# A change to a kernel

A Trainium2 kernel in raw Bass. Each change is traced through the code before it is run; then its result is given, and at the end why.

## The inputs

From the reference program:

~~~python
kernel_name = 'mk_seq_preln_d1_jaxref_r4_9e2440'
~~~

The reference program's inputs, by name, type and shape:

~~~text
L0_attn_x: float32 [2, 1024, 512]
L0_attn_wq: float32 [512, 512]
L0_attn_wk: float32 [512, 128]
L0_attn_wv: float32 [512, 128]
L0_attn_wo: float32 [512, 512]
L0_ffn_gate_W_packed: int32 [4096, 256]
L0_ffn_gate_scales: float32 [4096, 16]
L0_ffn_up_W_packed: int32 [4096, 256]
L0_ffn_up_scales: float32 [4096, 16]
L0_ffn_down_W_packed: int32 [512, 2048]
L0_ffn_down_scales: float32 [512, 128]
~~~

## The kernel

This version passes the check below. Parts that the changes do not touch are left out, as marked.

~~~python
from contextlib import ExitStack
import concourse.bass as bass
import numpy as np
from concourse import mybir
F32 = mybir.dt.float32
F32R = mybir.dt.float32r
BF16 = mybir.dt.bfloat16
FP8 = mybir.dt.float8e5
I32 = mybir.dt.int32
U32 = mybir.dt.uint32
ALU = mybir.AluOpType
ACT = mybir.ActivationFunctionType
AX_X = mybir.AxisListType.X
P = 128
B, T, D = 2, 1024, 512
HEADS, KV_HEADS, HD = 16, 4, 32
REP = HEADS // KV_HEADS
KV = KV_HEADS * HD
MLP, QBLOCK = 4096, 32
TILES = B * T // P
QT_TILES = T // P
DC = D // P
BANK = 512
EPS = 1e-5
MASKED = -1e30
VW = 2 * HD + 1
GELU_C, GELU_A = 0.7978845608028654, 0.044715
GROUP = 2 * P
GROUPS = MLP // GROUP
CHUNKS = B * T // BANK
WORDS = D // 2 * GROUP // P
CODE_SCALE = float(2 ** 14)
class Slots:
    def __init__(self, count, period, first, lag, lead=0):
        self.count, self.period, self.first, self.lag, self.lead = count, period, first, lag, lead
    def run(self, eng, emit):
        loops = (self.count - self.first) // self.period
        for j in range(-self.lead, self.first):
            emit(0, j)
        with eng.Fori(0, loops) as k:
            for j in range(self.first, self.first + self.period):
                emit(k, j)
        for j in range(self.first, self.count + self.lag - loops * self.period):
            emit(loops, j)
    def live(self, k, j):
        return not isinstance(k, int) or 0 <= self.period * k + j < self.count
def wait(eng, sem, value):
    if not isinstance(value, int) or value > 0:
        eng.wait_ge(sem, value)
def block_kernel(nc, x_in, wq_in, wk_in, wv_in, wo_in, rope_in, codes_in, scales_in, out):
    with ExitStack() as ctx:
        def sem(name):
            return ctx.enter_context(nc.semaphore(name))
        def in_scope(scope):
            return lambda name, cols, dt=F32: scope.enter_context(nc.sbuf_tensor(name, [P, cols], dt))
        sb = in_scope(ctx)
        x_res = sb("x_res", TILES * D)
        ident = sb("ident", P)
        ident_r = sb("ident_r", P, F32R)
# ... lines 60 to 70 left out
        neg_part = [sb(f"neg_part{r}", REP * 2) for r in range(2)]
        neg_max = sb("neg_max", REP)
        max_parts = [sb(f"max_parts{r}", REP * 2, F32R) for r in range(4)]
        inv_sum = [sb(f"inv_sum{r}", REP) for r in range(2)]
        with ExitStack() as scope_c:
            sb = in_scope(scope_c)
            q_nat = sb("q_nat", KV_HEADS * TILES * P)
# ... lines 78 to 80 left out
            with ExitStack() as scope_ab:
                sb = in_scope(scope_ab)
                v_parts = sb("v_parts", KV_HEADS * TILES * VW, F32R)
                k_stack = sb("k_stack", KV_HEADS * TILES * P, F32R)
                with ExitStack() as scope_a:
                    sb = in_scope(scope_a)
                    W = D + 2 * KV
# ... lines 88 to 96 left out
                k_blocks = sb("k_blocks", T, F32R)
                v_blocks = sb("v_blocks", QT_TILES * VW, F32R)
                probs = [sb(f"probs{r}", BANK) for r in range(4)]
                probs_hi = [sb(f"probs_hi{r}", BANK, F32R) for r in range(4)]
                probs_lo = [sb(f"probs_lo{r}", BANK, F32R) for r in range(4)]
                out_t = [sb(f"out_t{r}", BANK) for r in range(2)]
                part_hi = [sb(f"part_hi{r}", P) for r in range(2)]
                part_lo = [sb(f"part_lo{r}", P) for r in range(2)]
                q_parts = [sb(f"q_parts{r}", REP * 4 * HD, F32R) for r in range(2)]
                q_stack = [sb(f"q_stack{r}", REP * P, F32R) for r in range(QT_TILES)]
            with ExitStack() as scope_d:
                sb = in_scope(scope_d)
                xt_hi = sb("xt_hi", DC * B * T, F32R)
                xt_lo = sb("xt_lo", DC * B * T, F32R)
                wg_hi, wg_lo = [None, None], [None, None]
# ... lines 112 to 118 left out
        sb = in_scope(ctx)
# ... lines 120 to 124 left out
        psum = ctx.enter_context(nc.psum_tensor("psum", [P, 8 * BANK], F32))
        def bank(n, cols=BANK, at=0):
            return psum[:, n * BANK + at:n * BANK + at + cols]
        x_in_dma = [sem("x_in_dma0"), sem("x_in_dma1")]
        w_dma, rope_dma, wo_dma = sem("w_dma"), sem("rope_dma"), sem("wo_dma")
        consts = sem("consts")
# ... lines 131 to 136 left out
        b_q_hi, b_q_parts, b_qt_ps, b_qt_sb = sem("b_q_hi"), sem("b_q_parts"), sem("b_qt_ps"), sem("b_qt_sb")
        b_by_query, b_part_max, b_max, b_max_hi, b_max_parts, b_mt_ps, b_mt_sb = (sem("b_" + n) for n in (
            "by_query", "part_max", "max", "max_hi", "max_parts", "mt_ps", "mt_sb"))
        b_by_key, b_exp, b_pv = sem("b_by_key"), sem("b_exp"), sem("b_pv")
        b_hi = [sem("b_hi_even"), sem("b_hi_odd")]
        b_lo = [sem("b_lo_even"), sem("b_lo_odd")]
        b_k_dma, b_v_dma = ([sem(f"b_{n}_dma{half}") for half in range(2)] for n in "kv")
        b_out_sb, b_out_ps, b_inv, b_scaled, b_out = (sem("b_" + n) for n in (
            "out_sb", "out_ps", "inv", "scaled", "out"))
        c_attn, c_at_ps, c_at_hi, c_at_lo, c_proj, c_x, c_stats, c_mean, c_veps, c_rstd, c_xn, c_xt_ps, c_xt_hi, \
            c_xt_lo = (sem("c_" + n) for n in ("attn", "at_ps", "at_hi", "at_lo", "proj", "x", "stats", "mean",
                                               "veps", "rstd", "xn", "xt_ps", "xt_hi", "xt_lo"))
        codes_dma, scales_dma = sem("codes_dma"), sem("scales_dma")
# ... lines 150 to 153 left out
        out_dma = sem("out_dma")
        waits_of_pool, waits_of_dve = sem("waits_of_pool"), sem("waits_of_dve")
        passed = {}
        def wait_apart(eng, sem, value):
            wait(eng, sem, value)
            if not isinstance(value, int):
                eng.sem_inc(passed[eng.engine])
        def f32(ap):
            return ap.bitcast(F32)
        def by_g(ap, cols):
            return ap.rearrange("p (g c) -> p g c", g=KV_HEADS, c=cols)
        w_raw = q_nat[:, 0:DC * W]
        wo_raw = [t[:] for t in (*xn, *attn)]
        A = Slots(TILES, period=4, first=6, lag=4)
        def v_part(t, part):
            return by_g(v_parts[:], TILES * VW)[:, :, bass.ds(t * VW + part * HD, HD)]
        def x_tile(t):
            return x_res[:, bass.ds(t * D, D)]
        PAIR_CHUNKS = QT_TILES * (QT_TILES + 1) // 2
        UNITS = KV_HEADS * B * QT_TILES
        BS = Slots(KV_HEADS * B * PAIR_CHUNKS, period=PAIR_CHUNKS, first=10, lag=8, lead=25)
        LEAD_PARTS, LEAD_QUERIES, LEAD_QUERIES_SB = 24, 22, 21
        LEAD_BY_QUERY, LEAD_MAXIMA, LEAD_MAXIMA_SB = 14, 5, 4
        assert (LEAD_QUERIES - LEAD_MAXIMA) % PAIR_CHUNKS not in {
            (a * (a + 1) - b * (b + 1)) // 2 % PAIR_CHUNKS for a in range(QT_TILES) for b in range(QT_TILES)}
        FIRST_CHUNK = [i * (i + 1) // 2 for i in range(QT_TILES + 1)]
        def chunk(k, j):
            c = j % PAIR_CHUNKS
            i = max(i for i in range(QT_TILES) if FIRST_CHUNK[i] <= c)
            pair = k + j // PAIR_CHUNKS
            return pair, i, c - FIRST_CHUNK[i], QT_TILES * pair + i, PAIR_CHUNKS * k + j
        def unit_at(k, j):
            if not BS.live(k, j):
                return None
            pair, i, kb, u, _ = chunk(k, j)
            return (pair, i, u) if kb == 0 else None
        def units_before(k, j):
            if isinstance(k, int):
                j = min(j, PAIR_CHUNKS * (UNITS // QT_TILES - k))
                if PAIR_CHUNKS * k + j <= 0:
                    return 0
            return chunk(k, j - 1)[3] + 1
        def n_parts(i):
            return -(-(i + 1) * P // BANK)
        def pieces_of(i):
            out = []
            for c in range(n_parts(i)):
                keys = min((i + 1) * P - c * BANK, BANK)
                heads = min(REP, BANK // keys)
                out += [(range(h, h + heads), c, c * BANK, keys) for h in range(0, REP, heads)]
            return out
        PIECES_BEFORE = [sum(len(pieces_of(a)) for a in range(i)) for i in range(QT_TILES + 1)]
        def wo_part(k, j):
            return j + 8 if isinstance(k, int) and k == 0 and -8 <= j < DC - 8 else None
        def pieces_at(k, j):
            if not BS.live(k, j):
                return None, [], False
            pair, i, kb, u, _ = chunk(k, j)
            p = [(PIECES_BEFORE[-1] * pair + n, n % 2, *rest) for n, rest in enumerate(pieces_of(i), PIECES_BEFORE[i])]
            return (pair, i, u), p[len(p) * kb // (i + 1):len(p) * (kb + 1) // (i + 1)], kb == i
        C = Slots(TILES, period=2, first=6, lag=4)
        GROUP_ITEMS = CHUNKS * 2
        DS = Slots(GROUPS * GROUP_ITEMS, period=2 * GROUP_ITEMS, first=GROUP_ITEMS, lag=2)
        PIECE_AT = {2: 0, 4: 1, 6: 2}
        def piece(k, j):
            if j % GROUP_ITEMS in PIECE_AT and DS.live(k, j + GROUP_ITEMS):
                m = PIECE_AT[j % GROUP_ITEMS]
                g = j // GROUP_ITEMS + 1
                return m, g % 2, 6 * k + 3 * g + m
            return None
        def columns(buf, m):
            return buf[:, m * 2 * WORDS:(m + 1) * 2 * WORDS]
        CONSTS_A = 15
        def half_count(k, j):
            return PAIR_CHUNKS // 2 * k + j // 2 + 1
        block = ctx.enter_context(nc.Block())
        @block.sync
        def _(sp):
# ... lines 232 to 239 left out
            for c in range(DC):
                sp.dma_start(wo_raw[c], wo_in[c * P:(c + 1) * P, :]).then_inc(wo_dma, 16)
            sp.wait_ge(b_out, KV_HEADS * TILES)
            sp.wait_ge(wo_lo_done, DC)
            def load_group(g):
                sp.dma_start(codes[:], codes_in[bass.ds(g, 1), :, :].rearrange("g p w -> (g p) w")
                             ).then_inc(codes_dma, 16)
                sp.dma_start(scales[:], scales_in[bass.ds(g, 1), :, :].rearrange("g s w -> (g s) w").unsqueeze(1)
                             .broadcast_to([P // 16, 16, 3 * WORDS])).then_inc(scales_dma, 16)
# ... lines 249 to 259 left out
        def _(pool):
            passed[pool.engine] = waits_of_pool
            pool.memset(minus_half[:], -0.5).then_inc(consts, 1)
            pool.memset(ident[:], 0.0).then_inc(consts, 1)
            pool.memset(ident_bf[:], 0.0).then_inc(consts, 1)
            pool.memset(causal[:], 0.0).then_inc(consts, 1)
            pool.memset(causal_t[:], 0.0).then_inc(consts, 1)
            for r in range(2):
                first = by_g(k_parts[r][:], P)[:, :, 0:HD]
                pool.memset(f32(first), 0.0).then_inc(consts, 1)
            pool.wait_ge(consts, 7)
            for r in range(2):
                pool.memset(f32(by_g(k_parts[r][:], P)[:, :, 0:2]), 1.0).then_inc(consts, 1)
            v_ones = v_parts[:].rearrange("p (b c) -> p b c", c=VW)[:, :, VW - 1:VW]
            pool.memset(f32(v_ones), 1.0).then_inc(consts, 1)
            for m in (ident[:], ident_bf[:]):
                pool.affine_select(out=m, in_=m, compare_op=ALU.not_equal, fill=1.0, base=0,
                                   pattern=[[-1, P]], channel_multiplier=1).then_inc(consts, 1)
            pool.affine_select(out=causal[:], in_=causal[:], compare_op=ALU.is_ge, fill=MASKED, base=0,
                               pattern=[[-1, P]], channel_multiplier=1).then_inc(consts, 1)
            causal_t3 = causal_t[:].rearrange("p (h q) -> p h q", h=REP)
            pool.affine_select(out=causal_t3, in_=causal_t3, compare_op=ALU.is_ge, fill=MASKED, base=0,
                               pattern=[[0, REP], [1, P]], channel_multiplier=-1).then_inc(consts, 1)
            pool.wait_ge(consts, CONSTS_A - 1)
            pool.tensor_copy(ident_r[:], ident[:]).then_inc(consts, 1)
            def inverse_deviation(t, r, mean_sem, veps_sem, rstd_sem):
                wait_apart(pool, mean_sem, t + 1)
                pool.tensor_scalar(var_eps[:, r:r + 1], mean_var[:, 2 * r + 1:2 * r + 2], EPS, None,
                                   ALU.add).then_inc(veps_sem, 1)
                pool.wait_ge(veps_sem, t + 1)
                pool.tensor_tensor(rstd[:, r:r + 1], var_eps[:, r:r + 1], minus_half[:],
                                   ALU.pow).then_inc(rstd_sem, 1)
            def slot_a(k, j):
# ... lines 293 to 295 left out
                if A.live(k, j - 3):
# ... lines 297 to 314 left out
                    twice = k_nat[r][:].rearrange("p (g d) -> p g d", d=HD).unsqueeze(2).broadcast_to(
                        [P, KV_HEADS, 2, HD])
                    pool.tensor_copy(slots[:, :, 1:3, :], twice).then_inc(a_k_hi, 1)
                    pool.wait_ge(a_k_hi, t + 1)
                    pool.tensor_tensor(slots[:, :, 3, :], k_in, f32(slots[:, :, 1, :]),
                                       ALU.subtract).then_inc(a_k_parts, 1)
            A.run(pool, slot_a)
            pool.wait_ge(a_kt_sb, TILES)
            for r in range(2):
                pool.memset(f32(q_parts[r][:].rearrange("p (h c) -> p h c", h=REP)[:, :, 0:HD]), 0.0).then_inc(consts, 1)
            pool.wait_ge(consts, CONSTS_A + 2)
            def query_parts(pair, i, u):
                wait_apart(pool, b_qt_ps, u - 1)
                slots = q_parts[i % 2][:].rearrange("p (h s d) -> p h s d", h=REP, s=4)
                q_in = q_nat[:, bass.ds(u * P, P)].rearrange("p (h d) -> p h d", h=REP)
                pool.tensor_copy(slots[:, :, 1::2, :], q_in.unsqueeze(2).broadcast_to([P, REP, 2, HD])
                                 ).then_inc(b_q_hi, 1)
                wait_apart(pool, b_q_hi, u + 1)
                pool.tensor_tensor(slots[:, :, 2, :], q_in, f32(slots[:, :, 1, :]),
                                   ALU.subtract).then_inc(b_q_parts, 1)
            def load_blocks(pair, half):
                for dst, src, cols, done in ((k_blocks, k_stack, P, b_k_dma), (v_blocks, v_parts, VW, b_v_dma)):
                    n = QT_TILES // 2 * cols
                    pool.dma_start(dst[:, half * n:(half + 1) * n],
                                   src[:, bass.ds((2 * pair + half) * n, n)]).then_inc(done[half], 16)
            pool.wait_ge(a_rope, TILES)
            for half in range(2):
                load_blocks(0, half)
            def slot_b(k, j):
                if unit := unit_at(k, j + LEAD_PARTS):
                    query_parts(*unit)
                if BS.live(k, j - 1) and j % 2 == 1:
                    r = (j - 1) % 4
                    n = PAIR_CHUNKS * k + j - 1
                    pool.wait_ge(b_hi[0], half_count(k, j - 1))
                    pool.tensor_tensor(probs_lo[r][:], probs[r][:], f32(probs_hi[r][:]),
                                       ALU.subtract).then_inc(b_lo[0], 1)
                if BS.live(k, j - 4) and BS.live(k, j - 4 + PAIR_CHUNKS):
                    pair, i, kb, u, n = chunk(k, j - 4)
                    half = kb // (QT_TILES // 2)
                    if i == QT_TILES - 1 and kb % (QT_TILES // 2) == QT_TILES // 2 - 1:
                        pool.wait_ge(b_pv, n + 1)
                        load_blocks(pair + 1, half)
                if BS.live(k, j - 8):
                    pair, i, kb, u, n = chunk(k, j - 8)
                    if kb == i:
                        wait_apart(pool, b_scaled, u + 1)
                        pool.tensor_tensor(q_nat[:, bass.ds(u * P, P)], part_hi[i % 2][:], part_lo[i % 2][:],
                                           ALU.add).then_inc(b_out, 1)
            BS.run(pool, slot_b)
            pool.wait_ge(b_out, KV_HEADS * TILES)
            def weights_low(m, buf, n):
                pool.wait_ge(d_w_hi, n + 1)
                pool.tensor_tensor(columns(wg_lo[buf], m), w_full[:], f32(columns(wg_hi[buf], m)),
                                   ALU.subtract).then_inc(d_w_lo, 1)
            for m in range(3):
                weights_low(m, 0, m)
            def slot_c(k, j):
                t = 2 * k + j
                if C.live(k, j):
                    wait_apart(pool, c_at_ps, t - 1)
                    pool.tensor_copy(by_g(attn[j % 2][:], P),
                                     q_nat[:].rearrange("p (g c) -> p g c", g=KV_HEADS)[:, :, bass.ds(t * P, P)]
                                     ).then_inc(c_attn, 1)
                if C.live(k, j - 2):
                    inverse_deviation(t - 2, j % 2, c_mean, c_veps, c_rstd)
            C.run(pool, slot_c)
            def slot_d(k, j):
                s = DS.period * k + j
                if p := piece(k, j):
                    weights_low(*p)
                if DS.live(k, j):
                    pool.wait_ge(d_y_hi, s + 1)
                    pool.tensor_tensor(act_lo[j % 4][:], y_buf[j % 2][:], f32(act_hi[j % 4][:]),
                                       ALU.subtract).then_inc(d_y_lo, 1)
            DS.run(pool, slot_d)
        @block.scalar
        def _(act):
            w3 = w_raw.rearrange("p (c n) -> p c n", c=DC)
            for src, at, n in ((wq_in, 0, D), (wk_in, D, KV), (wv_in, D + KV, KV)):
                act.dma_start(w3[:, :, at:at + n], src.rearrange("(c p) n -> p c n", p=P)).then_inc(w_dma, 16)
            for b in range(B):
                act.dma_start(rope[:].rearrange("p (b n c) -> p b n c", b=B, n=QT_TILES)[:, b],
# ... lines 398 to 419 left out
            A.run(act, slot_a)
            def queries_out(pair, i, u):
                act.wait_ge(b_qt_ps, u + 1)
                act.activation(q_stack[i][:], bank(5), ACT.Copy).then_inc(b_qt_sb, 1)
            def maxima_out(pair, i, u):
                act.wait_ge(b_mt_ps, u + 1)
                act.activation(q_stack[i][0:2, :], psum[0:2, 5 * BANK:6 * BANK], ACT.Copy).then_inc(b_mt_sb, 1)
            def slot_b(k, j):
                if (c := wo_part(k, j)) is not None:
                    act.wait_ge(wo_dma, 16 * DC)
                    act.activation(wo_hi[:, c * D:(c + 1) * D], wo_raw[c], ACT.Copy).then_inc(wo_hi_done, 1)
                if unit := unit_at(k, j + LEAD_MAXIMA_SB):
                    maxima_out(*unit)
                if unit := unit_at(k, j + LEAD_QUERIES_SB):
                    queries_out(*unit)
                if BS.live(k, j):
                    pair, i, kb, u, n = chunk(k, j)
                    act.wait_ge(b_by_key, n + 1)
                    wait(act, b_pv, n - 3)
                    act.activation(probs[j % 4][:], bank(2 + j % 2), ACT.Exp).then_inc(b_exp, 1)
                    if j % 2 == 0:
                        act.wait_ge(b_exp, n + 1)
                        act.activation(probs_hi[j % 4][:], probs[j % 4][:], ACT.Copy).then_inc(b_hi[0], 1)
                if BS.live(k, j - 4):
                    pair, i, kb, u, n = chunk(k, j - 4)
                    if kb == i:
                        act.wait_ge(b_pv, n + 1)
                        wait(act, b_out_ps, u - 1)
                        act.activation(out_t[i % 2][0:VW, :], bank(4 + 3 * (i % 2))[0:VW, :],
                                       ACT.Copy).then_inc(b_out_sb, 1)
            BS.run(act, slot_b)
            def weights_high(m, buf, n):
                act.wait_ge(d_w, n + 1)
                act.activation(columns(wg_hi[buf], m), w_full[:], ACT.Copy).then_inc(d_w_hi, 1)
            for m in range(3):
                weights_high(m, 0, m)
            def slot_c(k, j):
                t = 2 * k + j
                if C.live(k, j - 1):
                    r = (j - 1) % 2
                    act.wait_ge(c_at_ps, t)
                    wait(act, c_proj, t - 2)
                    act.activation(lhs_hi[r][:], bank(r), ACT.Copy).then_inc(c_at_hi, 1)
                if C.live(k, j - 4):
                    act.wait_ge(c_xt_ps, t - 3)
                    act.activation(xt_hi[:].rearrange("p (c t) -> p c t", c=DC)[:, :, bass.ds((t - 4) * P, P)],
                                   bank(4 + j % 2).rearrange("p (c t) -> p c t", c=DC),
                                   ACT.Copy).then_inc(c_xt_hi, 1)
            C.run(act, slot_c)
            def slot_d(k, j):
# ... lines 470 to 477 left out
                if p := piece(k, j):
                    wait(act, d_down, DS.period * k + j // GROUP_ITEMS * GROUP_ITEMS)
                    weights_high(*p)
                if DS.live(k, j):
# ... lines 482 to 486 left out
        def _(dve):
            passed[dve.engine] = waits_of_dve
            def moments(t, r, r4, stats_sem, mean_sem):
                st = stats[:, 6 * r:6 * r + 6]
                dve.bn_stats(st, x_tile(t)).then_inc(stats_sem, 1)
                wait_apart(dve, stats_sem, t + 1)
                dve.bn_aggr(mean_var[:, 2 * r4:2 * r4 + 2], st).then_inc(mean_sem, 1)
            def normalise(t, r, r4, xn_sem):
                dve.tensor_scalar(xn[r][:], x_tile(t), mean_var[:, 2 * r4:2 * r4 + 1], rstd[:, r4:r4 + 1],
                                  ALU.subtract, ALU.mult).then_inc(xn_sem, 1)
            def slot_a(k, j):
# ... lines 498 to 509 left out
                if A.live(k, j - 3):
# ... lines 511 to 515 left out
                    for i, (at, n) in enumerate(((0, HEADS), (D, KV_HEADS))):
                        for which, dst in enumerate((by_cos[r], by_sin[r])):
                            table = rope[:, bass.ds((t - 3) * 4 * HD + (2 * i + which) * HD, HD)]
                            last = dve.tensor_tensor(
                                dst[:, at:at + n * HD].rearrange("p (h d) -> p h d", d=HD),
                                qk_raw[r][:, at:at + n * HD].rearrange("p (h d) -> p h d", d=HD),
                                table.unsqueeze(1).broadcast_to([P, n, HD]), ALU.mult)
                    last.then_inc(a_rope, 1)
                if A.live(k, j - 1):
                    r = (j - 1) % 2
                    dve.wait_ge(a_xt_hi, t)
                    dve.tensor_tensor(lhs_lo[r][:], bank(r), f32(lhs_hi[r][:]), ALU.subtract).then_inc(a_xt_lo, 1)
            A.run(dve, slot_a)
            def row_maxima(unit, its_pieces, last):
                pair, i, u = unit
                for n, r, heads, c, at, keys in its_pieces:
                    dve.wait_ge(b_by_query, n + 1)
                    dve.tensor_reduce(
                        neg_part[i % 2][:].rearrange("p (h c) -> p h c", h=REP)[:, heads.start:heads.stop, c],
                        bank(r, len(heads) * keys).rearrange("p (h k) -> p h k", h=len(heads)), axis=AX_X,
                        op=ALU.max, negate=True).then_inc(b_part_max, 1)
                if last:
                    dve.wait_ge(b_part_max, its_pieces[-1][0] + 1)
                    each = neg_part[i % 2][:].rearrange("p (h c) -> p h c", h=REP)[:, :, 0:n_parts(i)]
                    dve.tensor_reduce(neg_max[:], each, axis=AX_X, op=ALU.min).then_inc(b_max, 1)
                    dve.wait_ge(b_max, u + 1)
                    wait(dve, b_mt_ps, u - 3)
                    both = max_parts[i % 4][:].rearrange("p (h s) -> p h s", h=REP)
                    dve.tensor_copy(both[:, :, 0], neg_max[:]).then_inc(b_max_hi, 1)
                    dve.wait_ge(b_max_hi, u + 1)
                    dve.tensor_tensor(both[:, :, 1], neg_max[:], f32(both[:, :, 0]),
                                      ALU.subtract).then_inc(b_max_parts, 1)
            def slot_b(k, j):
                if (c := wo_part(k, j)) is not None:
                    part = slice(c * D, (c + 1) * D)
                    dve.wait_ge(wo_hi_done, c + 1)
                    dve.tensor_tensor(wo_lo[:, part], wo_raw[c], f32(wo_hi[:, part]),
                                      ALU.subtract).then_inc(wo_lo_done, 1)
                unit, its_pieces, last = pieces_at(k, j + LEAD_BY_QUERY)
                if unit:
                    row_maxima(unit, its_pieces, last)
                if BS.live(k, j - 1) and j % 2 == 0:
                    r = (j - 1) % 4
                    dve.wait_ge(b_exp, PAIR_CHUNKS * k + j)
                    dve.tensor_copy(probs_hi[r][:], probs[r][:]).then_inc(b_hi[1], 1)
                    dve.wait_ge(b_hi[1], half_count(k, j - 1))
                    dve.tensor_tensor(probs_lo[r][:], probs[r][:], f32(probs_hi[r][:]),
                                      ALU.subtract).then_inc(b_lo[1], 1)
                if BS.live(k, j - 7):
                    pair, i, kb, u, n = chunk(k, j - 7)
                    if kb == i:
                        out3 = bank(6, REP * VW).rearrange("p (h c) -> p h c", h=REP)
                        inv = inv_sum[i % 2]
                        dve.wait_ge(b_out_ps, u + 1)
                        dve.reciprocal(inv[:], out3[:, :, VW - 1]).then_inc(b_inv, 1)
                        dve.wait_ge(b_inv, u + 1)
                        wait(dve, b_out, u - 1)
                        inv3 = inv[:].unsqueeze(2).broadcast_to([P, REP, HD])
                        for dst, at in ((part_hi, 0), (part_lo, HD)):
                            last = dve.tensor_tensor(dst[i % 2][:].rearrange("p (h d) -> p h d", h=REP),
                                                     out3[:, :, at:at + HD], inv3, ALU.mult)
                        last.then_inc(b_scaled, 1)
            BS.run(dve, slot_b)
            def unpack(m, n, group_count):
                if m == 0:
                    dve.wait_ge(codes_dma, group_count)
# ... lines 582 to 597 left out
                for nibble in range(2):
                    last = dve.scalar_tensor_tensor(w_full[:, nibble * WORDS:(nibble + 1) * WORDS],
                                                    value[:, 2 * nibble, :], CODE_SCALE,
                                                    scales[:, m * WORDS:(m + 1) * WORDS], ALU.mult, ALU.mult)
                last.then_inc(d_w, 1)
            for m in range(3):
                unpack(m, m, 16)
# ... lines 605 to 649 left out
        def _(pe):
            pe.wait_ge(consts, CONSTS_A)
            pe.wait_ge(w_lo_done, 1)
            def split_product(dst, lhs, rhs, first=True, last=True, n=DC):
                for c in range(n):
                    for q, (a, b) in enumerate(((0, 0), (0, 1), (1, 0))):
                        mm = pe.matmul(dst, lhs(a, c), rhs(b, c), start=first and c == 0 and q == 0,
                                       stop=last and c == n - 1 and q == 2)
                return mm
            def slot_a(k, j):
                t = A.period * k + j
                if A.live(k, j - 1):
# ... lines 662 to 664 left out
                    for c in range(DC):
                        tr = pe.transpose(bank(r, P, c * P), xn[r][:, c * P:(c + 1) * P], ident[:])
                    tr.then_inc(a_xt_ps, 1)
                if A.live(k, j - 2):
                    r = j % 2
# ... lines 670 to 673 left out
                    for dst, at, n in ((bank(2 + 2 * r), 0, D), (bank(3 + 2 * r, 2 * KV), D, 2 * KV)):
                        mm = split_product(
                            dst, lambda a, c: (lhs_hi, lhs_lo)[a][r][:, c * P:(c + 1) * P],
                            lambda b, c: (w_hi, w_lo)[b][:, c * W + at:c * W + at + n])
                    mm.then_inc(a_qkv_ps, 1)
                if A.live(k, j - 4):
                    r = j % 2
                    pe.wait_ge(a_k_parts, t - 3)
                    wait(pe, a_kt_sb, t - 5)
                    for g in range(KV_HEADS):
                        tr = pe.transpose(bank(6 + r, P, g * P), f32(k_parts[r][:, g * P:(g + 1) * P]), ident[:])
                    tr.then_inc(a_kt_ps, 1)
            A.run(pe, slot_a)
            pe.wait_ge(a_kt_sb, TILES)
            def queries(pair, i, u, maxima_before):
                pe.wait_ge(b_q_parts, u + 1)
                wait(pe, b_qt_sb, u)
                wait(pe, b_mt_sb, maxima_before)
                for h in range(REP):
                    tr = pe.transpose(bank(5, P, h * P), f32(q_parts[i % 2][:, h * P:(h + 1) * P]), ident[:])
                tr.then_inc(b_qt_ps, 1)
            def maxima(pair, i, u, queries_before):
                pe.wait_ge(b_max_parts, u + 1)
                wait(pe, b_qt_sb, queries_before)
                wait(pe, b_mt_sb, u)
                for h in range(REP):
                    tr = pe.matmul(psum[0:2, 5 * BANK + h * P:5 * BANK + (h + 1) * P],
                                   max_parts[i % 4][:, 2 * h:2 * h + 2], ident_r[:], start=True, stop=True)
                tr.then_inc(b_mt_ps, 1)
            def scores_by_query(unit, its_pieces):
                pair, i, u = unit
                for n, r, heads, c, at, keys in its_pieces:
                    pe.wait_ge(b_qt_sb, u + 1)
                    wait(pe, b_part_max, n - 1)
                    diagonal = at + keys == (i + 1) * P
                    for place, h in enumerate(heads):
                        mm = pe.matmul(bank(r, keys, place * keys), q_stack[i][:, h * P:(h + 1) * P],
                                       k_stack[:, bass.ds(pair * T + at, keys)], start=True, stop=not diagonal)
                        if diagonal:
                            mm = pe.matmul(bank(r, P, (place + 1) * keys - P), ident_bf[:], causal[:],
                                           start=False, stop=True)
                    mm.then_inc(b_by_query, 1)
            def slot_b(k, j):
                if unit := unit_at(k, j + LEAD_MAXIMA):
                    maxima(*unit, units_before(k, j + LEAD_QUERIES))
                if unit := unit_at(k, j + LEAD_QUERIES):
                    queries(*unit, units_before(k, j + LEAD_MAXIMA))
                if BS.live(k, j):
                    pair, i, kb, u, n = chunk(k, j)
                    if kb == 0:
                        pe.wait_ge(b_mt_sb, u + 1)
                    if kb == i:
                        pe.wait_ge(b_k_dma[kb // (QT_TILES // 2)], 16 * (pair + 1))
                    wait(pe, b_exp, n - 1)
                    mm = pe.matmul(bank(2 + j % 2), k_blocks[:, kb * P:(kb + 1) * P], q_stack[i][:],
                                   start=True, stop=kb != i)
                    if kb == i:
                        mm = pe.matmul(bank(2 + j % 2), ident_bf[:], causal_t[:], start=False, stop=True)
                    mm.then_inc(b_by_key, 1)
                unit, its_pieces, _ = pieces_at(k, j + LEAD_BY_QUERY)
                if unit:
                    scores_by_query(unit, its_pieces)
                if BS.live(k, j - 3):
                    pair, i, kb, u, n = chunk(k, j - 3)
                    if kb == 0:
                        wait(pe, b_out_sb, u - 1)
                    if kb == i:
                        pe.wait_ge(b_v_dma[kb // (QT_TILES // 2)], 16 * (pair + 1))
                    r = (j - 3) % 4
                    pe.wait_ge(b_lo[r % 2], half_count(k, j - 3))
                    for q, part in enumerate((probs_hi, probs_lo)):
                        mm = pe.matmul(bank(4 + 3 * (i % 2))[0:VW, :], v_blocks[:, kb * VW:(kb + 1) * VW], part[r][:],
                                       start=kb == 0 and q == 0, stop=kb == i and q == 1)
                    mm.then_inc(b_pv, 1)
                if BS.live(k, j - 6):
                    pair, i, kb, u, n = chunk(k, j - 6)
                    if kb == i:
                        pe.wait_ge(b_out_sb, u + 1)
                        wait(pe, b_scaled, u)
                        for h in range(REP):
                            tr = pe.transpose(bank(6, VW, h * VW), out_t[i % 2][0:VW, h * P:(h + 1) * P],
                                              ident[0:VW, 0:VW])
                        tr.then_inc(b_out_ps, 1)
            BS.run(pe, slot_b)
            pe.wait_ge(wo_lo_done, DC)
            pe.wait_ge(b_out, KV_HEADS * TILES)
            def slot_c(k, j):
                t = 2 * k + j
                if C.live(k, j - 1):
# ... lines 763 to 765 left out
                    for c in range(DC):
                        tr = pe.transpose(bank(r, P, c * P), attn[r][:, c * P:(c + 1) * P], ident[:])
                    tr.then_inc(c_at_ps, 1)
                if C.live(k, j - 2):
                    r = j % 2
# ... lines 771 to 773 left out
                    mm = split_product(bank(2 + r), lambda a, c: (lhs_hi, lhs_lo)[a][r][:, c * P:(c + 1) * P],
                                       lambda b, c: (wo_hi, wo_lo)[b][:, c * D:(c + 1) * D])
                    mm.then_inc(c_proj, 1)
                if C.live(k, j - 4):
                    r = j % 2
                    pe.wait_ge(c_xn, t - 3)
                    wait(pe, c_xt_lo, t - 5)
                    for c in range(DC):
                        half, parity = c // 2, c % 2
                        tr = pe.transpose(bank(4 + r, P, c * P),
                                          xn[r][:, half * 2 * P + parity:(half + 1) * 2 * P:2], ident[:])
                    tr.then_inc(c_xt_ps, 1)
            C.run(pe, slot_c)
            pe.wait_ge(c_xt_lo, TILES)
            def slot_d(k, j):
                s = DS.period * k + j
                if DS.live(k, j):
                    g, chunk, half = j // GROUP_ITEMS, j // 2 % CHUNKS, j % 2
                    wait(pe, d_y, s - 1)
                    for m, done in ((0, d_gate), (1, d_up)):
                        if j % GROUP_ITEMS == 0:
                            pe.wait_ge(d_w_lo, 6 * k + 3 * g + m + 1)
                        split_product(
# ... lines 797 to 800 left out
                            lambda b, c: (xt_hi, xt_lo)[b][:, c * B * T + chunk * BANK:
                                                           c * B * T + (chunk + 1) * BANK]).then_inc(done, 1)
                if DS.live(k, j - 2):
                    i = j - 2
# ... lines 805 to 818 left out
def rope_tables():
    freqs = (1.0 / np.float32(10000.0) ** (np.arange(0, HD, 2, dtype=np.float32) / np.float32(HD))).astype(np.float32)
    angle = np.arange(T, dtype=np.float32)[:, None] * freqs[None, :]
    cos, sin = np.cos(angle), np.sin(angle)
    q = np.concatenate([cos, cos, sin, -sin], axis=1)
    return np.concatenate([q, q / np.float32(np.sqrt(HD))], axis=1).astype(np.float32)
def kernel(**inputs):
# ... lines 826 to 828 left out
    pair, blocks = P, GROUP // QBLOCK
# ... lines 830 to 844 left out
    args = [nc.dram_tensor(f"in_{n}", v.shape, mybir.dt.from_np(v.dtype), kind="ExternalInput").ap()
            for n, v in arrays.items()]
    out = nc.dram_tensor("out", (B * T, D), F32, kind="ExternalOutput").ap()
# ... lines 848 to 851 left out
~~~

## The check

Each version is built for the chip and then run in the instruction-level simulator with its race detector on. The run must end, and the outputs must be finite and agree with the reference within bounds. A version can fail by a data race, a semaphore race, a deadlock, NaN or inf, wrong values, a read of memory that it has not written, or a refusal by the build. The simulator fills memory that was never written with NaN and refuses most reads of bytes that still belong to an earlier tile.

## Change 1, to the kernel above

~~~diff
--- before.py
+++ after.py
@@ -102,7 +102,7 @@
                 out_t = [sb(f"out_t{r}", BANK) for r in range(2)]
                 part_hi = [sb(f"part_hi{r}", P) for r in range(2)]
                 part_lo = [sb(f"part_lo{r}", P) for r in range(2)]
-                q_parts = [sb(f"q_parts{r}", REP * 4 * HD, F32R) for r in range(2)]
+                q_parts = [sb(f"q_parts{r}", REP * 4 * HD, F32R) for r in range(4)]
                 q_stack = [sb(f"q_stack{r}", REP * P, F32R) for r in range(QT_TILES)]
             with ExitStack() as scope_d:
                 sb = in_scope(scope_d)
@@ -140,7 +140,7 @@
         b_by_key, b_exp, b_pv = sem("b_by_key"), sem("b_exp"), sem("b_pv")
         b_hi = [sem("b_hi_even"), sem("b_hi_odd")]
         b_lo = [sem("b_lo_even"), sem("b_lo_odd")]
-        b_k_dma, b_v_dma = ([sem(f"b_{n}_dma{half}") for half in range(2)] for n in "kv")
+        b_k_dma, b_v_dma = ([sem(f"b_{n}_dma{group}") for group in range(3)] for n in "kv")
         b_out_sb, b_out_ps, b_inv, b_scaled, b_out = (sem("b_" + n) for n in (
             "out_sb", "out_ps", "inv", "scaled", "out"))
         c_attn, c_at_ps, c_at_hi, c_at_lo, c_proj, c_x, c_stats, c_mean, c_veps, c_rstd, c_xn, c_xt_ps, c_xt_hi, \
@@ -169,19 +169,20 @@
             return by_g(v_parts[:], TILES * VW)[:, :, bass.ds(t * VW + part * HD, HD)]
         def x_tile(t):
             return x_res[:, bass.ds(t * D, D)]
+        ORDER = (0, 7, 1, 6, 2, 5, 3, 4)
+        PLACE = [ORDER.index(i) for i in range(QT_TILES)]
+        FIRST_CHUNK = [sum(i + 1 for i in ORDER[:place]) for place in range(QT_TILES)]
+        BLOCK_GROUPS = ((0, 2), (2, 5), (5, 8))
+        GROUP_OF = {first: group for group, (first, _) in enumerate(BLOCK_GROUPS)}
         PAIR_CHUNKS = QT_TILES * (QT_TILES + 1) // 2
         UNITS = KV_HEADS * B * QT_TILES
-        BS = Slots(KV_HEADS * B * PAIR_CHUNKS, period=PAIR_CHUNKS, first=10, lag=8, lead=25)
-        LEAD_PARTS, LEAD_QUERIES, LEAD_QUERIES_SB = 24, 22, 21
-        LEAD_BY_QUERY, LEAD_MAXIMA, LEAD_MAXIMA_SB = 14, 5, 4
-        assert (LEAD_QUERIES - LEAD_MAXIMA) % PAIR_CHUNKS not in {
-            (a * (a + 1) - b * (b + 1)) // 2 % PAIR_CHUNKS for a in range(QT_TILES) for b in range(QT_TILES)}
-        FIRST_CHUNK = [i * (i + 1) // 2 for i in range(QT_TILES + 1)]
+        BS = Slots(KV_HEADS * B * PAIR_CHUNKS, period=PAIR_CHUNKS, first=8, lag=8, lead=28)
+        LEAD_PARTS, LEAD_QUERIES, LEAD_BY_QUERY, LEAD_MAXIMA = 26, 21, 15, 5
         def chunk(k, j):
             c = j % PAIR_CHUNKS
-            i = max(i for i in range(QT_TILES) if FIRST_CHUNK[i] <= c)
+            place = max(n for n in range(QT_TILES) if FIRST_CHUNK[n] <= c)
             pair = k + j // PAIR_CHUNKS
-            return pair, i, c - FIRST_CHUNK[i], QT_TILES * pair + i, PAIR_CHUNKS * k + j
+            return pair, ORDER[place], c - FIRST_CHUNK[place], QT_TILES * pair + place, PAIR_CHUNKS * k + j
         def unit_at(k, j):
             if not BS.live(k, j):
                 return None
@@ -202,14 +203,15 @@
                 heads = min(REP, BANK // keys)
                 out += [(range(h, h + heads), c, c * BANK, keys) for h in range(0, REP, heads)]
             return out
-        PIECES_BEFORE = [sum(len(pieces_of(a)) for a in range(i)) for i in range(QT_TILES + 1)]
+        PIECES_BEFORE = [sum(len(pieces_of(i)) for i in ORDER[:place]) for place in range(QT_TILES + 1)]
         def wo_part(k, j):
             return j + 8 if isinstance(k, int) and k == 0 and -8 <= j < DC - 8 else None
         def pieces_at(k, j):
             if not BS.live(k, j):
                 return None, [], False
             pair, i, kb, u, _ = chunk(k, j)
-            p = [(PIECES_BEFORE[-1] * pair + n, n % 2, *rest) for n, rest in enumerate(pieces_of(i), PIECES_BEFORE[i])]
+            p = [(PIECES_BEFORE[-1] * pair + n, n % 2, *rest) for n, rest in enumerate(
+                pieces_of(i), PIECES_BEFORE[PLACE[i]])]
             return (pair, i, u), p[len(p) * kb // (i + 1):len(p) * (kb + 1) // (i + 1)], kb == i
         C = Slots(TILES, period=2, first=6, lag=4)
         GROUP_ITEMS = CHUNKS * 2
@@ -320,26 +322,36 @@
                                        ALU.subtract).then_inc(a_k_parts, 1)
             A.run(pool, slot_a)
             pool.wait_ge(a_kt_sb, TILES)
-            for r in range(2):
+            for r in range(4):
                 pool.memset(f32(q_parts[r][:].rearrange("p (h c) -> p h c", h=REP)[:, :, 0:HD]), 0.0).then_inc(consts, 1)
-            pool.wait_ge(consts, CONSTS_A + 2)
+            pool.wait_ge(consts, CONSTS_A + 4)
             def query_parts(pair, i, u):
-                wait_apart(pool, b_qt_ps, u - 1)
-                slots = q_parts[i % 2][:].rearrange("p (h s d) -> p h s d", h=REP, s=4)
-                q_in = q_nat[:, bass.ds(u * P, P)].rearrange("p (h d) -> p h d", h=REP)
+                wait_apart(pool, b_qt_ps, u - 3)
+                slots = q_parts[PLACE[i] % 4][:].rearrange("p (h s d) -> p h s d", h=REP, s=4)
+                q_in = q_nat[:, bass.ds((QT_TILES * pair + i) * P, P)].rearrange("p (h d) -> p h d", h=REP)
                 pool.tensor_copy(slots[:, :, 1::2, :], q_in.unsqueeze(2).broadcast_to([P, REP, 2, HD])
                                  ).then_inc(b_q_hi, 1)
                 wait_apart(pool, b_q_hi, u + 1)
                 pool.tensor_tensor(slots[:, :, 2, :], q_in, f32(slots[:, :, 1, :]),
                                    ALU.subtract).then_inc(b_q_parts, 1)
-            def load_blocks(pair, half):
-                for dst, src, cols, done in ((k_blocks, k_stack, P, b_k_dma), (v_blocks, v_parts, VW, b_v_dma)):
-                    n = QT_TILES // 2 * cols
-                    pool.dma_start(dst[:, half * n:(half + 1) * n],
-                                   src[:, bass.ds((2 * pair + half) * n, n)]).then_inc(done[half], 16)
+            def load_blocks(pair, dst, src, cols, group, done):
+                first, end = BLOCK_GROUPS[group]
+                pool.dma_start(dst[:, first * cols:end * cols],
+                               src[:, bass.ds((QT_TILES * pair + first) * cols, (end - first) * cols)]
+                               ).then_inc(done[group], 16)
             pool.wait_ge(a_rope, TILES)
-            for half in range(2):
-                load_blocks(0, half)
+            for group in range(3):
+                load_blocks(0, k_blocks, k_stack, P, group, b_k_dma)
+                load_blocks(0, v_blocks, v_parts, VW, group, b_v_dma)
+            def reload(k, j, lag, used, dst, src, cols, done):
+                if not (BS.live(k, j - lag) and BS.live(k, j - lag + PAIR_CHUNKS)):
+                    return
+                pair, i, kb, u, n = chunk(k, j - lag)
+                for group, (first, end) in enumerate(BLOCK_GROUPS):
+                    last_user = [tile for tile in ORDER if tile >= first][-1]
+                    if (i, kb) == (last_user, min(last_user, end - 1)):
+                        pool.wait_ge(used, n + 1)
+                        load_blocks(pair + 1, dst, src, cols, group, done)
             def slot_b(k, j):
                 if unit := unit_at(k, j + LEAD_PARTS):
                     query_parts(*unit)
@@ -349,17 +361,13 @@
                     pool.wait_ge(b_hi[0], half_count(k, j - 1))
                     pool.tensor_tensor(probs_lo[r][:], probs[r][:], f32(probs_hi[r][:]),
                                        ALU.subtract).then_inc(b_lo[0], 1)
-                if BS.live(k, j - 4) and BS.live(k, j - 4 + PAIR_CHUNKS):
-                    pair, i, kb, u, n = chunk(k, j - 4)
-                    half = kb // (QT_TILES // 2)
-                    if i == QT_TILES - 1 and kb % (QT_TILES // 2) == QT_TILES // 2 - 1:
-                        pool.wait_ge(b_pv, n + 1)
-                        load_blocks(pair + 1, half)
+                reload(k, j, 2, b_by_key, k_blocks, k_stack, P, b_k_dma)
+                reload(k, j, 5, b_pv, v_blocks, v_parts, VW, b_v_dma)
                 if BS.live(k, j - 8):
                     pair, i, kb, u, n = chunk(k, j - 8)
                     if kb == i:
                         wait_apart(pool, b_scaled, u + 1)
-                        pool.tensor_tensor(q_nat[:, bass.ds(u * P, P)], part_hi[i % 2][:], part_lo[i % 2][:],
+                        pool.tensor_tensor(q_nat[:, bass.ds((QT_TILES * pair + i) * P, P)], part_hi[PLACE[i] % 2][:], part_lo[PLACE[i] % 2][:],
                                            ALU.add).then_inc(b_out, 1)
             BS.run(pool, slot_b)
             pool.wait_ge(b_out, KV_HEADS * TILES)
@@ -428,10 +436,6 @@
                 if (c := wo_part(k, j)) is not None:
                     act.wait_ge(wo_dma, 16 * DC)
                     act.activation(wo_hi[:, c * D:(c + 1) * D], wo_raw[c], ACT.Copy).then_inc(wo_hi_done, 1)
-                if unit := unit_at(k, j + LEAD_MAXIMA_SB):
-                    maxima_out(*unit)
-                if unit := unit_at(k, j + LEAD_QUERIES_SB):
-                    queries_out(*unit)
                 if BS.live(k, j):
                     pair, i, kb, u, n = chunk(k, j)
                     act.wait_ge(b_by_key, n + 1)
@@ -440,12 +444,16 @@
                     if j % 2 == 0:
                         act.wait_ge(b_exp, n + 1)
                         act.activation(probs_hi[j % 4][:], probs[j % 4][:], ACT.Copy).then_inc(b_hi[0], 1)
+                if unit := unit_at(k, j + LEAD_MAXIMA):
+                    maxima_out(*unit)
+                if unit := unit_at(k, j + LEAD_QUERIES):
+                    queries_out(*unit)
                 if BS.live(k, j - 4):
                     pair, i, kb, u, n = chunk(k, j - 4)
                     if kb == i:
                         act.wait_ge(b_pv, n + 1)
                         wait(act, b_out_ps, u - 1)
-                        act.activation(out_t[i % 2][0:VW, :], bank(4 + 3 * (i % 2))[0:VW, :],
+                        act.activation(out_t[PLACE[i] % 2][0:VW, :], bank(4 + 3 * (PLACE[i] % 2))[0:VW, :],
                                        ACT.Copy).then_inc(b_out_sb, 1)
             BS.run(act, slot_b)
             def weights_high(m, buf, n):
@@ -531,16 +539,16 @@
                 for n, r, heads, c, at, keys in its_pieces:
                     dve.wait_ge(b_by_query, n + 1)
                     dve.tensor_reduce(
-                        neg_part[i % 2][:].rearrange("p (h c) -> p h c", h=REP)[:, heads.start:heads.stop, c],
+                        neg_part[PLACE[i] % 2][:].rearrange("p (h c) -> p h c", h=REP)[:, heads.start:heads.stop, c],
                         bank(r, len(heads) * keys).rearrange("p (h k) -> p h k", h=len(heads)), axis=AX_X,
                         op=ALU.max, negate=True).then_inc(b_part_max, 1)
                 if last:
                     dve.wait_ge(b_part_max, its_pieces[-1][0] + 1)
-                    each = neg_part[i % 2][:].rearrange("p (h c) -> p h c", h=REP)[:, :, 0:n_parts(i)]
+                    each = neg_part[PLACE[i] % 2][:].rearrange("p (h c) -> p h c", h=REP)[:, :, 0:n_parts(i)]
                     dve.tensor_reduce(neg_max[:], each, axis=AX_X, op=ALU.min).then_inc(b_max, 1)
                     dve.wait_ge(b_max, u + 1)
                     wait(dve, b_mt_ps, u - 3)
-                    both = max_parts[i % 4][:].rearrange("p (h s) -> p h s", h=REP)
+                    both = max_parts[PLACE[i] % 4][:].rearrange("p (h s) -> p h s", h=REP)
                     dve.tensor_copy(both[:, :, 0], neg_max[:]).then_inc(b_max_hi, 1)
                     dve.wait_ge(b_max_hi, u + 1)
                     dve.tensor_tensor(both[:, :, 1], neg_max[:], f32(both[:, :, 0]),
@@ -565,14 +573,14 @@
                     pair, i, kb, u, n = chunk(k, j - 7)
                     if kb == i:
                         out3 = bank(6, REP * VW).rearrange("p (h c) -> p h c", h=REP)
-                        inv = inv_sum[i % 2]
+                        inv = inv_sum[PLACE[i] % 2]
                         dve.wait_ge(b_out_ps, u + 1)
                         dve.reciprocal(inv[:], out3[:, :, VW - 1]).then_inc(b_inv, 1)
                         dve.wait_ge(b_inv, u + 1)
                         wait(dve, b_out, u - 1)
                         inv3 = inv[:].unsqueeze(2).broadcast_to([P, REP, HD])
                         for dst, at in ((part_hi, 0), (part_lo, HD)):
-                            last = dve.tensor_tensor(dst[i % 2][:].rearrange("p (h d) -> p h d", h=REP),
+                            last = dve.tensor_tensor(dst[PLACE[i] % 2][:].rearrange("p (h d) -> p h d", h=REP),
                                                      out3[:, :, at:at + HD], inv3, ALU.mult)
                         last.then_inc(b_scaled, 1)
             BS.run(dve, slot_b)
@@ -690,7 +698,7 @@
                 wait(pe, b_qt_sb, u)
                 wait(pe, b_mt_sb, maxima_before)
                 for h in range(REP):
-                    tr = pe.transpose(bank(5, P, h * P), f32(q_parts[i % 2][:, h * P:(h + 1) * P]), ident[:])
+                    tr = pe.transpose(bank(5, P, h * P), f32(q_parts[PLACE[i] % 4][:, h * P:(h + 1) * P]), ident[:])
                 tr.then_inc(b_qt_ps, 1)
             def maxima(pair, i, u, queries_before):
                 pe.wait_ge(b_max_parts, u + 1)
@@ -698,7 +706,7 @@
                 wait(pe, b_mt_sb, u)
                 for h in range(REP):
                     tr = pe.matmul(psum[0:2, 5 * BANK + h * P:5 * BANK + (h + 1) * P],
-                                   max_parts[i % 4][:, 2 * h:2 * h + 2], ident_r[:], start=True, stop=True)
+                                   max_parts[PLACE[i] % 4][:, 2 * h:2 * h + 2], ident_r[:], start=True, stop=True)
                 tr.then_inc(b_mt_ps, 1)
             def scores_by_query(unit, its_pieces):
                 pair, i, u = unit
@@ -714,16 +722,12 @@
                                            start=False, stop=True)
                     mm.then_inc(b_by_query, 1)
             def slot_b(k, j):
-                if unit := unit_at(k, j + LEAD_MAXIMA):
-                    maxima(*unit, units_before(k, j + LEAD_QUERIES))
-                if unit := unit_at(k, j + LEAD_QUERIES):
-                    queries(*unit, units_before(k, j + LEAD_MAXIMA))
                 if BS.live(k, j):
                     pair, i, kb, u, n = chunk(k, j)
                     if kb == 0:
                         pe.wait_ge(b_mt_sb, u + 1)
-                    if kb == i:
-                        pe.wait_ge(b_k_dma[kb // (QT_TILES // 2)], 16 * (pair + 1))
+                    if kb in GROUP_OF and PLACE[i] < 2:
+                        pe.wait_ge(b_k_dma[GROUP_OF[kb]], 16 * (pair + 1))
                     wait(pe, b_exp, n - 1)
                     mm = pe.matmul(bank(2 + j % 2), k_blocks[:, kb * P:(kb + 1) * P], q_stack[i][:],
                                    start=True, stop=kb != i)
@@ -733,16 +737,20 @@
                 unit, its_pieces, _ = pieces_at(k, j + LEAD_BY_QUERY)
                 if unit:
                     scores_by_query(unit, its_pieces)
+                if unit := unit_at(k, j + LEAD_MAXIMA):
+                    maxima(*unit, units_before(k, j + LEAD_QUERIES))
+                if unit := unit_at(k, j + LEAD_QUERIES):
+                    queries(*unit, units_before(k, j + LEAD_MAXIMA + 1))
                 if BS.live(k, j - 3):
                     pair, i, kb, u, n = chunk(k, j - 3)
                     if kb == 0:
                         wait(pe, b_out_sb, u - 1)
-                    if kb == i:
-                        pe.wait_ge(b_v_dma[kb // (QT_TILES // 2)], 16 * (pair + 1))
+                    if kb in GROUP_OF and PLACE[i] < 2:
+                        pe.wait_ge(b_v_dma[GROUP_OF[kb]], 16 * (pair + 1))
                     r = (j - 3) % 4
                     pe.wait_ge(b_lo[r % 2], half_count(k, j - 3))
                     for q, part in enumerate((probs_hi, probs_lo)):
-                        mm = pe.matmul(bank(4 + 3 * (i % 2))[0:VW, :], v_blocks[:, kb * VW:(kb + 1) * VW], part[r][:],
+                        mm = pe.matmul(bank(4 + 3 * (PLACE[i] % 2))[0:VW, :], v_blocks[:, kb * VW:(kb + 1) * VW], part[r][:],
                                        start=kb == 0 and q == 0, stop=kb == i and q == 1)
                     mm.then_inc(b_pv, 1)
                 if BS.live(k, j - 6):
@@ -751,7 +759,7 @@
                         pe.wait_ge(b_out_sb, u + 1)
                         wait(pe, b_scaled, u)
                         for h in range(REP):
-                            tr = pe.transpose(bank(6, VW, h * VW), out_t[i % 2][0:VW, h * P:(h + 1) * P],
+                            tr = pe.transpose(bank(6, VW, h * VW), out_t[PLACE[i] % 2][0:VW, h * P:(h + 1) * P],
                                               ident[0:VW, 0:VW])
                         tr.then_inc(b_out_ps, 1)
             BS.run(pe, slot_b)
~~~

### Trace

1. The hunks, in order.
- `q_parts` grows from 2 to 4 buffers (512 fp32 words, 2 KiB per partition each).
- `b_k_dma` and `b_v_dma` get 3 semaphores each instead of 2.
- Tile order becomes `ORDER`, with `PLACE`, `FIRST_CHUNK`, `BLOCK_GROUPS`, new leads, `first=8, lead=28`; `chunk` returns `u` by place; the assert on the leads goes.
- `PIECES_BEFORE` and `pieces_at` follow the order (banks 0 and 1).
- Pool: four memsets, `query_parts` waits `u - 3`, `q_nat` is indexed by tile, three-group `load_blocks`, new `reload`.
- ACT: `maxima_out` and `queries_out` move after the exp, in PE's slots; `out_t` and banks 4/7 go by place.
- DVE: `neg_part`, `max_parts`, `inv_sum`, `part_hi/lo` go by place.
- PE: DMA waits on `kb in GROUP_OF and PLACE[i] < 2`; maxima and queries come after the by-query scores; buffers and banks go by place.

2. Space. Growth is 2 × 2048 = 4096 bytes per partition in the attention scope. Lines 60 to 70 and 78 to 80 are left out, so the total cannot be formed. The visible tensors of that scope come to roughly 173 KiB, which shows no overflow of the about 208 KiB usable. Two more semaphores do not visibly fill the 256 on the core, of which some are reserved.

3. Chunk arithmetic. Sizes in order are 1,8,2,7,3,6,4,5, so `FIRST_CHUNK` = 0,1,9,11,18,21,27,31 and the sum is 36. `BS` has 288 chunks and loops = (288-8)//36 = 7. The prologue is j=-28..7, the loop 8..43 with k=0..6, the tail 8..43 with k=7. The largest lookahead in the loop is 216+43+26 = 285 < 288. The last output is chunk 35 at j=43. The earliest lead, 26, fits in 28. Parity and mod 4 survive, since 36 is divisible by 4 and there are 8 units per pair.

4. Pieces. Per tile 0..7: 1,2,4,4,5,6,8,8, total 38, even, so `n % 2` alternates banks across pairs. `wait(pe, b_part_max, n - 1)` frees the bank that piece n-2 used. The last slot of each unit has at least one piece, so `its_pieces[-1]` exists.

5. `q_parts`. Unit u reuses the buffer of u-4; `wait_apart(pool, b_qt_ps, u - 3)` means units 0..u-4 were transposed. The zero slots are written for r=0..3 and `CONSTS_A + 4` counts four memsets. Columns 1, 2 and 3 of each head are then written before `b_q_parts`. The memsets come after `a_kt_sb` reaches `TILES`, as before; the two new buffers and the shifted `q_stack` overlay other phase A bytes. Could an engine still be in A there? The last `a_kt_sb` needs PE's transposes after `a_k_parts`, whose inputs come through the rotated k. Some of that chain (slot_a) is left out; the visible part orders PE, ACT and Pool work, and DVE's rotation should precede the k parts.

6. `q_nat`. Query reads and output writes both use `(QT_TILES * pair + i) * P`, the same tile; the write is at the unit's last chunk + 8, the read at its first chunk - 26. A tile's output never lands on a tile not yet read.

7. K and V reload, by hand. Group 0: last tile is 4, key (4,1), chunk 32. Group 1: (4,4), chunk 35. Group 2 (blocks 5..7): the last tile ≥5 in `ORDER` is 5, key (5,5), chunk 26. These are the final readers of each range. K reloads at j=34, 37, 28; V at 37, 40, 31; all fall once in the loop range 8..43. At k=6 pair 7 is loaded; at k=7 liveness needs j<2 for K or j<5 for V, so nothing is loaded out of range. `pool.wait_ge(used, n + 1)` orders the overwrite after the last matmul.

8. Who waits for the blocks? Tile 0 at kb 0 waits group 0; tile 7 at kb 0, 2, 5 waits all groups. Every later tile follows on PE. Each DMA semaphore has one transfer in flight, as the next is issued only after matmuls behind PE's wait of `16 * (pair + 1)`. A full 16 means landed, as the Trainium skill's DMA page says. Could it hang? V group 1 is issued at Pool slot 40, after PE slot 38's PV; PE needs it in slot 42. K group 1 is issued at 37 and needed at 39. No cycle.

9. Bank 5 and the removed assert. Leads 21 and 5 differ by 16, and 27-11=16, so both kinds meet in slot 6. PE issues maxima first, with `units_before(k, j + LEAD_QUERIES)` = queries of earlier slots; then queries with `LEAD_MAXIMA + 1`, including this slot's maxima. ACT evacuates maxima then queries, the same order. ACT's exp before them waits on this slot's by-key (already issued) and on PV n-4 of PE slot j-1. The collision is handled.

10. `q_stack[i]`. Scores by query for tile 7 end in slot c-8; maxima overwrite rows 0:2 only after PE's maxima at c-5. By-key at c waits `b_mt_sb` u+1. The next pair's queries come at c+15, after by-key ends at c+7 at the latest; ACT waits on `b_qt_ps`, and PE completes matmuls in program order per the Trainium skill's TensorE page.

11. Output chain, shortest neighbours. With tile 0 as unit u ending at L, u-1 ended at L-1. PE transposes at L+6 and waits `b_scaled` u, produced in DVE slot L+6, which needs PE slot L+5 and by-query work that precedes the transposes. For PV, unit u+2 starts no sooner than L+2, so PV is at PE slot L+5 and the `b_out_sb` copy at ACT slot L+4. Both resolve. ACT's `b_out_ps` wait refers to a unit ended at least 6 chunks before, so PE slot L at most.

12. Register wait values at k=0. ACT at chunk 8 (u=1) waits `b_out_ps` for 0, and DVE waits `b_out` for 0. Is this negative or unmeetable? It is zero, met at once, and correct as no earlier user of that buffer exists. No other printed value goes below 1 in the loop.

13. `max_parts` waits `b_mt_ps` u-3 for unit u-4, and `part_hi/lo` waits `b_out` u-1 for u-2; both now cycle by place, matching u. `neg_part`, `inv_sum`, `out_t` and banks 4/7 cycle the same way, with readers changed alike.

14. Weighing. No fault is found. The riskiest new access is the group 1 K/V overwrite beside tile 4 and the next tile 0; it is closed by `pool.wait_ge(used, n + 1)` and the tile 7 waits. Remaining doubt lies in the unseen space total and in phase A bytes under the new buffers. The forecast is a pass.

Verdict before the run: it passes the check (chance of passing: 86 in 100).

### Result

The version passed the check.

## Why change 1 passed

A near version failed with a data race:

~~~text
RaceCondition: Single-core race (core 0)
READ(k_blocks) without proper synchronization with prior op WRITE(k_blocks) that updates b_k_dma2 to 32, but this READ only waited on b_k_dma2 >= 16. The prior op is SDMA packets on SWDGE queue 0 (qPoolDynamic) engines 0,1,2,3,4,5,6,7,8,9,10,11,12,13,14,15 (#6 on engine 0).
Prior Instruction I-510 :  PL DMACopy out=[dt.float32r@k_blocks_set+640:[[1024, 128], [1, 384]]] in=[dt.float32r@k_stack_set:R[Pool_tmp_508][[8192, 128], [1, 384]]] queue=qPoolDynamic mode=Copy oob_is_err=True cce_op=AluOpType.bypass single_packet=False ant_dge_precooked=False  update:S[b_k_dma2]+=16
[cut]
~~~

From that version to this one:

~~~diff
--- before.py
+++ after.py
@@ -349,6 +349,6 @@
                 pair, i, kb, u, n = chunk(k, j - lag)
                 for group, (first, end) in enumerate(BLOCK_GROUPS):
-                    last_user = [tile for tile in ORDER if tile >= end - 1][-1]
-                    if (i, kb) == (last_user, end - 1):
+                    last_user = [tile for tile in ORDER if tile >= first][-1]
+                    if (i, kb) == (last_user, min(last_user, end - 1)):
                         pool.wait_ge(used, n + 1)
                         load_blocks(pair + 1, dst, src, cols, group, done)
~~~

The easiest place to break was the moment `reload` overwrites a block group that later tiles in `ORDER` still read. Group 2 holds blocks 5 to 7. Its readers are tile 7 (chunks 6 to 8), tile 6 (chunks 16 and 17) and tile 5 (chunk 26). `tile >= first` picks tile 5, and `min(last_user, end - 1)` picks key block 5. So `pool.wait_ge(used, n + 1)` waits for chunk 26, and K is reloaded in slot 28, V in slot 31.

The near version used `tile >= end - 1`, which for group 2 gives (7, 7), chunk 8, so K was reloaded from slot 10. Groups 0 and 1 get (4, 1) and (4, 4) under either formula. The message fits: I-510 writes `k_blocks` at +640, which is 5 × 128, for 384 columns, and takes `b_k_dma2` to 32. The reader had waited only for 16, pair 0's value. That reader is cut from the message; it is likely a tile 6 or tile 5 matmul, since those take no DMA wait of their own under `PLACE[i] < 2`.

The deciding rule, from the code and the message, is that a reload must follow the last reader in the new order; the same Pool wait stood in both versions and protects only with the right `n`.

On a chip. No chip run of this version is shown, and a pass in the simulator leaves that open.

The trace in hindsight. The forecast was right. Step 7 decided it: it derived chunks 32, 35 and 26 as the final readers and tied the reload to them; step 8 closed the other side.

Step 14 makes no false claim about the code, but it places the greatest risk poorly, at "the group 1 K/V overwrite beside tile 4 and the next tile 0". Tile 0 reads only block 0, in group 0, and the near fault was in group 2. On the Pool side it credits `pool.wait_ge(used, n + 1)`, which does hold for group 1; that line also stood in the failing version, and for group 2 the `last_user` choice is what differs.

Steps 2 and 5 rested partly on left-out lines (the space total, phase A's rotation). The pass settles that the kernel builds and that the checker finds no race there.

To carry over. When a tile order is permuted and shared blocks are reloaded in groups, list every reader of each group in the new order and check that the reload waits for the last one, which need not be the tile that reads the group's last block.
